# A change to a kernel

A Trainium2 kernel in raw Bass. Each change is traced through the code before it is run; then its result is given, and at the end why.

## The inputs

From the reference program:

~~~python
kernel_name = 'mk_metaformer_d4_conv_nchw256_r4_1cf09a'
~~~

The reference program's inputs, by name, type and shape:

~~~text
x: float32 [16, 64, 16, 16]
L0_conv_conv_up_w: float32 [32, 64, 3, 3]
L0_conv_conv_up_b: float32 [32]
L0_conv_centroids: float32 [32, 64]
L0_conv_upfc_w: float32 [64, 2048]
L0_conv_upfc_b: float32 [64]
L0_conv_t1_w: float32 [64, 128, 1, 1]
L0_conv_t1_b: float32 [64]
L0_conv_t2_w: float32 [64, 64, 1, 1]
L0_conv_t2_b: float32 [64]
L0_ffn_attention_mask: float32 [8, 1, 1, 1024]
L0_ffn_wr: float32 [64, 1]
L0_ffn_br: float32 [1]
L0_ffn_w1: float32 [64, 256]
L0_ffn_b1: float32 [256]
L0_ffn_w2: float32 [256, 64]
L0_ffn_b2: float32 [64]
L1_conv_w1: float32 [32, 64]
L1_conv_w2: float32 [64, 32]
L1_conv_w_enc: float32 [1, 64]
L1_conv_b_enc: float32 [1]
L1_ffn_gate_w: float32 [64, 16]
L1_ffn_gate_b: float32 [16]
L1_ffn_w1: float32 [16, 64, 128]
L1_ffn_w2: float32 [16, 64, 128]
L1_ffn_w3: float32 [16, 128, 64]
L2_conv_wq: float32 [128, 64]
L2_conv_wdw: float32 [64, 1, 3, 3]
L2_conv_wpw: float32 [256, 64]
L2_conv_wout: float32 [64, 128]
L2_conv_bout: float32 [64]
L2_ffn_Wr: float32 [64, 8]
L2_ffn_br: float32 [8]
L2_ffn_ln_g: float32 [8, 64]
L2_ffn_ln_b: float32 [8, 64]
L2_ffn_W1: float32 [8, 64, 256]
L2_ffn_b1: float32 [8, 256]
L2_ffn_W2: float32 [8, 256, 64]
L2_ffn_b2: float32 [8, 64]
L3_conv_w: float32 [64, 64, 3, 3]
L3_ffn_Wr: float32 [64, 8]
L3_ffn_br: float32 [8]
L3_ffn_W1: float32 [8, 64, 128]
L3_ffn_b1: float32 [8, 128]
L3_ffn_W2: float32 [8, 128, 64]
L3_ffn_b2: float32 [8, 64]
L3_ffn_gamma: float32 [64]
L3_ffn_beta: float32 [64]
~~~

## The kernel

This version passes the check below. Parts that the changes do not touch are left out, as marked.

~~~python
from contextlib import ExitStack, contextmanager
import concourse.bass as bass
from concourse import mybir
F32 = mybir.dt.float32
F32R = mybir.dt.float32r
I32 = mybir.dt.int32
ALU = mybir.AluOpType
ACT = mybir.ActivationFunctionType
X_AXIS = mybir.AxisListType.X
P = 128
B, C, H, W = 16, 64, 16, 16
PIX = H * W
TOK = B * PIX
NT = TOK // P
G = 4
TG = NT // G
# ... lines 17 to 19 left out
NCHUNK = TOK // CHUNK
# ... lines 21 to 24 left out
TOPK0 = PIX // 2 - 1
E1, H1 = 16, 128
E2, H2 = 8, 256
# ... lines 28 to 30 left out
def build(nc, a, out):
    ctx = ExitStack()
    with ctx:
# ... lines 34 to 75 left out
        ps = ctx.enter_context(nc.psum_tensor("ps", [P, 8, 512], F32))
# ... lines 77 to 81 left out
        X = sb("X", [P, NT, C])
        XIN = sb("XIN", [P, B // 2, PIX])
# ... lines 84 to 106 left out
        convT = [sb(f"convT{i}", [P, 2, PIX], region="early") for i in range(2)]
# ... lines 108 to 138 left out
        mlp_hid = [sb(f"mlp_hid{i}", [P, 2, PIX], region="early") for i in range(2)]
        mlp_out = [sb(f"mlp_out{i}", [P, 2, PIX], region="early") for i in range(2)]
        wr0 = sb("wr0", [P, 1], region="early")
        wr_slide = sb("wr_slide", [P, 2 * B - 2], region="early")
        br0 = sb("br0", [P, 1])
# ... lines 144 to 147 left out
        wl = sb("wl", [B, PIX], region="early")
        wm = sb("wm", [P, NT])
        tk = sb("tk", [B, PIX + 1], region="early")
# ... lines 151 to 177 left out
        disp_dram = [nc.dram_tensor(f"disp_dram{ne}", [NCHUNK, ne, CHUNK], F32).ap() for ne in (E1, E2)]
# ... lines 179 to 190 left out
        route2 = [route(U[:, :, :], NT, E2)]
# ... lines 192 to 218 left out
        gw_6 = sb("gw_6", [P, E2])
        gw2_6 = sb("gw2_6", [P, 2, E2], F32R)
        b_gw_6 = sb("b_gw_6", [P, E2])
        lng_raw = sb("lng_raw", [E2, P])
        lnb_raw = sb("lnb_raw", [E2, C])
        lng = sb("lng", [P, E2])
        lnb = sb("lnb", [C, E2])
        b1_raw = sb("b1_raw", [2 * E2, P])
        b1_6 = sb("b1_6", [P, 2 * E2])
        b1_t = sb("b1_t", [P, 2 * E2])
        b2_6 = sb("b2_6", [P, E2 // 2])
        w1_raw = sb("w1_raw", [P, E2, H2], region="mid")
        w1_6 = sb("w1_6", [P, 2, E2, H2], F32R, region="mid")
        w1_whole = over("w1_whole", "w1_6", [P, 2, E2, H2])
        w2_6 = sb("w2_6", [P, E2, 2, C], region="late")
# ... lines 234 to 241 left out
        conv_copy = [sb(f"conv_copy{i}", [P, 2, PIX], region="last") for i in range(2)]
# ... lines 243 to 251 left out
        im = [sb(f"im{i}", [B, E3], region="last") for i in range(8)]
        i1 = [sb(f"i1_{i}", [B, 1], region="last") for i in range(4)]
# ... lines 254 to 265 left out
        w1_pick = [sb(f"w1_pick{i}", [P, 2, H3], region="last") for i in range(2)]
        w2_pick = [sb(f"w2_pick{i}", [P, C], region="last") for i in range(8)]
        gelu_buf = [hid_buf[i // 2][:, (i % 2) * PIX:(i % 2 + 1) * PIX] for i in range(8)]
        sum_copy = [sb(f"sum_copy{i}", [P, PIX], region="last") for i in range(2)]
# ... lines 270 to 290 left out
        vlink, plink = vchain.link, pchain.link
# ... lines 292 to 303 left out
        def wwait(eng, key):
            eng.wait_ge(w_loaded[key][0], w_loaded[key][1])
# ... lines 306 to 322 left out
        def consts_pool(pool):
            plink(pool.memset(ident[:, :], 0.0))
            pool.affine_select(out=ident[:, :], in_=ident[:, :], compare_op=ALU.not_equal, fill=1.0, base=0,
# ... lines 326 to 334 left out
        s_cu, s_t, s_fc = [[sem(f"w_{part}_{step}") for step in ("ps", "copied")] for part in ("cu", "t", "fc")]
        def keep_clock(pe, bank, count, tile=None):
            tile = ones if tile is None else tile
            for _ in range(count):
                pe.matmul(ps[:, bank, 0:P], tile[:, :], tile[:, :], start=True, stop=True)
        def xt_tensor(pe):
            pe.wait_ge(s["ident"], 1)
            keep_clock(pe, 2, 5, ident)
# ... lines 343 to 352 left out
        def w0_tensor(pe):
            wwait(pe, "cu")
# ... lines 355 to 358 left out
            wwait(pe, "t1"); wwait(pe, "t2"); wwait(pe, "cent")
# ... lines 360 to 363 left out
            keep_clock(pe, 2, 11, ident)
        def fc_tensor(pe):
            wwait(pe, "fc")
# ... lines 367 to 421 left out
        def ln_norm(act, g, rstd_sem, u_sem, src=X, dst=None, by_dve=TG // 2):
            act.wait_ge(*rstd_sem(g + 1))
            for t in range(by_dve, TG):
                tt = g * TG + t
                last = act.activation(U[:, tt, :] if dst is None else dst[:, t, :], src[:, tt, :], ACT.Identity,
                                      bias=nmr[:, tt:tt + 1], scale=rstd[:, tt:tt + 1])
            last.then_inc(u_sem.sem, 1)
# ... lines 429 to 451 left out
        def chunk_norm(act, i, rstd_sem, u_sem, src=X, dst=U):
            act.wait_ge(*rstd_sem(i + 1))
            for t in range(4):
                one = bass.ds(i * 4 + t, 1)
                last = act.activation(dst[:, one, :], src[:, one, :], ACT.Identity, bias=nmr[:, one], scale=rstd[:, one])
# ... lines 457 to 463 left out
        def ln_norm_vector(dve, g, rstd_sem, u_sem, src=X, dst=None, by_dve=TG // 2):
            if by_dve:
                dve.wait_ge(*rstd_sem(g + 1))
            for t in range(by_dve):
# ... lines 468 to 470 left out
            if by_dve:
# ... lines 472 to 484 left out
        def to_padded(act, bank, xp, qi, done, extra_wait=None):
# ... lines 486 to 490 left out
        sig1 = signals((G, "c0_v c0_var c0_scale c0_xc c0_fs c0_xs c0_lt c0_sub c0_le c0_sa c0_up"),
                       (G, "c0_ft_ps c0_ft c0_xt_ps c0_xp c0_cv_ps c0_cv"),
                       (1, "u_block u_sq u_n2 u_sqrt u_inv u_bc u_share u_tot u_tsq u_upn u_fc u_upv u_v u_vd"),
                       (G, "t_h_ps t_h t_o_ps t_o t_b_ps x1"))
# ... lines 495 to 561 left out
        def c0_scalar(act):
            act.wait_ge(s["consts"], NCONST)
            wwait(act, "b_cu")
# ... lines 565 to 571 left out
            def conv_out(g):
# ... lines 573 to 575 left out
                for r in range(2):
                    last = act.activation(convT[g % 2][:, r, :], ps[:, 2 + r, 0:PIX], ACT.Identity, bias=b_cu[:, :])
# ... lines 578 to 595 left out
        def c0_tensor(pe):
# ... lines 597 to 606 left out
            def conv(g):
                xp = padded_pair[g % 2][:, :, :].rearrange("p q (y x) -> p q y x", x=PADW)
                if g == 0:
                    keep_clock(pe, 2, 2, ident)
# ... lines 611 to 613 left out
                for step in range(5):
                    for part in range(2):
                        t = 5 * part + step
                        if t == 9:
                            continue
                        dy, dx = t // 3, t % 3
                        for q in range(2):
                            for r in range(2):
                                cols = slice((2 * q + part) * K0, (2 * q + part + 1) * K0)
                                last = pe.matmul(ps[cols, 2 + r, 0:PIX], w_cu_t[half(r), t, :],
                                                 xp[half(r), q, dy:dy + H, dx:dx + W], start=(step == 0), stop=(t in (4, 8)))
                last.then_inc(m["c0_cv_ps"].sem, 1)
            def logits_t(g):
# ... lines 627 to 630 left out
                keep_clock(pe, 6, 2, ident)
# ... lines 632 to 655 left out
            for g in range(G + 1):
# ... lines 657 to 660 left out
                if g == G:
                    keep_clock(pe, 1, 8)
                if g >= 1:
                    pool_up(g - 1)
                    if g == G - 1:
                        keep_clock(pe, 1, 3)
                    features(g - 1)
        def u_vector(dve):
# ... lines 669 to 701 left out
            wwait(dve, "b_fc")
# ... lines 703 to 705 left out
            wwait(dve, "b_t1")
# ... lines 707 to 716 left out
        def u_tensor(pe):
            pe.wait_ge(*m["c0_cv"](G))
            fc_tensor(pe)
            keep_clock(pe, 1, 4)
# ... lines 721 to 726 left out
            keep_clock(pe, 1, 3)
# ... lines 728 to 739 left out
            keep_clock(pe, 1, 4)
# ... lines 741 to 750 left out
        def t_tensor(pe):
            def hidden(g):
                if g >= 2:
                    pe.wait_ge(*m["t_h"](g - 1))
                for r in range(2):
                    for q in range(2):
                        last = pe.matmul(ps[half(q), T_HID[g % 2][r], 0:PIX], t1a_t[half(r), :],
                                         tokP[half(r), (2 * g + q) * PIX:(2 * g + q + 1) * PIX], start=True, stop=True)
                last.then_inc(m["t_h_ps"].sem, 1)
            def outp(g):
# ... lines 761 to 763 left out
                for q in range(2):
                    for r in range(2):
                        last = pe.matmul(ps[half(r), 4 + q, 0:PIX], t2_t[half(q), :], mlp_hid[g % 2][half(q), r, :], start=True, stop=True)
                last.then_inc(m["t_o_ps"].sem, 1)
            def back(g):
                pe.wait_ge(*m["t_o"](g + 1))
                if g >= 2:
                    pe.wait_ge(*m["x1"](g - 1))
# ... lines 772 to 775 left out
                last.then_inc(m["t_b_ps"].sem, 1)
# ... lines 777 to 785 left out
        def t_scalar(act):
            act.wait_ge(*m["u_vd"](1))
            wwait(act, "b_t2")
            def first(g):
# ... lines 790 to 792 left out
                for r in range(2):
                    last = act.activation(mlp_hid[g % 2][:, r, :], ps[:, T_HID[g % 2][r], 0:PIX], ACT.Relu, bias=V[:, g, r:r + 1])
                last.then_inc(m["t_h"].sem, 1)
            def second(g):
# ... lines 797 to 799 left out
                for q in range(2):
                    last = act.activation(mlp_out[g % 2][:, q, :], ps[:, 4 + q, 0:PIX], ACT.Relu, bias=b_t2[:, :])
# ... lines 802 to 808 left out
        def t_vector(dve):
            for g in range(G):
                xs = X[:, g * TG:(g + 1) * TG, :]
                dve.wait_ge(*m["t_b_ps"](g + 1))
                dve.tensor_tensor(xs, xs, ps[:, g % 2, :].rearrange("p (t c) -> p t c", c=C), ALU.add).then_inc(m["x1"].sem, 1)
                ln_stats_of(dve, g, m["x1"], m["f_var"])
        sig2 = signals((G, "f_var f_rstd f_xd f_xu f_u f_yb x2 f_y_ps f_y f_yt_ps f_ft_ps f_ft"),
                       (1, "f_tk_ps f_mask f_mt_ps f_wm"), (2 * NCHUNK, "f_h_ps f_h"))
        m.update(sig2)
        def f_sync(sp):
            for h in range(2):
                wdma(sp, "wr0", wr0[h * C:(h + 1) * C, :], a["L0_ffn_wr"])
            wdma(sp, "wr0", br0[:, :], a["L0_ffn_br"].unsqueeze(0).to_broadcast([P, 1]))
# ... lines 822 to 830 left out
        def ln_vector(dve, rstd_sem, u_sem, fs_sem, ps_sem, extra=None, by_dve=TG // 2):
            for g in range(G):
                sl = slice(g * TG, (g + 1) * TG)
                ln_norm_vector(dve, g, rstd_sem, u_sem, by_dve=by_dve)
# ... lines 835 to 839 left out
        def ln_tensor(pe, fs_sem, ps_sem, ft_sem, first_wait=(), then=None, fill=None):
            for g in range(G):
                pe.wait_ge(*fs_sem(g + 1))
                if g >= 1:
                    pe.wait_ge(*ft_sem(2 * g))
                else:
                    for sem_, v in first_wait:
                        pe.wait_ge(*sem_(v))
                transpose_tiles(pe, tok_split[g % 2], (0, 1), ps_sem)
                if fill:
                    fill(pe, g)
                if g >= 1 and then:
                    then(g - 1)
            if then:
                pe.wait_ge(*ft_sem(2 * G))
                then(G - 1)
        def ln_scalar(act, rstd_sem, u_sem, ps_sem, ft_sem, first_wait=(), sums=None, by_dve=TG // 2):
            ln_norm(act, 0, rstd_sem, u_sem, by_dve=by_dve)
            for g in range(G):
                if g + 1 < G:
                    ln_norm(act, g + 1, rstd_sem, u_sem, by_dve=by_dve)
                if g == 0:
                    for sem_, v in first_wait:
                        act.wait_ge(*sem_(v))
                for j in (2 * g, 2 * g + 1):
                    act.wait_ge(*ps_sem(j + 1))
                    if sums is None:
                        act.activation(tokT[:, j * CHUNK:(j + 1) * CHUNK], ps[:, j % 2, :], ACT.Copy).then_inc(ft_sem.sem, 1)
                        continue
                    for r in range(2):
                        src, dst = [x.rearrange("p (h r s) -> p r h s", h=2, r=2)[:, r, :, :]
                                    for x in (ps[:, j % 2, :], tokT[:, j * CHUNK:(j + 1) * CHUNK])]
                        last = act.activation(dst, src, ACT.Copy, accum_out=sums[:, 2 * j + r:2 * j + r + 1])
# ... lines 873 to 895 stand in the diff
            dve.scalar_tensor_tensor(tk[:, 0:PIX], tk[:, 0:PIX], -2.9e38, wl[:, :], ALU.is_le, ALU.mult).then_inc(m["f_mask"].sem, 1)
            v_consts(dve)
            dve.wait_ge(*m["f_mt_ps"](1))
            dve.tensor_copy(wm[:, :].rearrange("p (q h r) -> p q h r", h=2, r=2),
                            ps[:, 7, 0:2 * B].rearrange("p (h q r) -> p q h r", h=2, r=2)).then_inc(m["f_wm"].sem, 1)
            dve.wait_ge(*m["f_wm"](1))
            for g in range(G):
                sl = slice(g * TG, (g + 1) * TG)
                dve.wait_ge(*m["f_yt_ps"](g + 1))
                dve.wait_ge(*m["f_u"](g + 1))
                dve.tensor_tensor(Y[:, sl, :], ps[:, YB[g], :].rearrange("p (t c) -> p t c", c=C), bc(wm[:, sl], C),
                                  ALU.mult).then_inc(m["f_yb"].sem, 1)
                dve.wait_ge(*m["f_yb"](g + 1))
                dve.tensor_tensor(X[:, sl, :], X[:, sl, :], Y[:, sl, :], ALU.add).then_inc(m["x2"].sem, 1)
                ln_stats_of(dve, g, m["x2"], m["v_var"])
            ln_norm_vector(dve, G - 1, m["v_rstd"], m["v_u"])
            dve.sem_inc(m["v_last"].sem, 1)
        def f_weights(dve):
            wwait(dve, "wr0")
            vlink(dve.memset(wr_slide[:, :], 0.0))
            for r in range(2):
                rows = slice(r * C, (r + 1) * C)
                last = dve.tensor_copy(wr_slide[rows, B - 2 + r:B - 1 + r], wr0[rows, :])
            last.then_inc(s_wr, 1)
        s_wr = sem("wr_placed")
        def f_scalar(act):
# ... lines 922 to 932 stand in the diff
            def gelu(u):
                for r in range(2):
                    act.wait_ge(*m["f_h_ps"](2 * u + r + 1))
                    if u >= 4:
                        act.wait_ge(*m["f_y_ps"](u // 2 - 1))
                    act.activation(ffn_hid[u % 4][:, r, :], ps[:, HID0[u % 2] + r, :], ACT.Gelu_apprx_tanh,
                                   bias=b_f1[:, u % 2:u % 2 + 1]).then_inc(m["f_h"].sem, 1)
            def move(g):
                act.wait_ge(*m["f_y_ps"](g + 1))
                if g >= 2:
                    act.wait_ge(*m["f_yt_ps"](g - 1))
                act.activation(ffn_outT[g % 2][:, :], ps[:, 4, :], ACT.Identity, bias=b_f2[:, :]).then_inc(m["f_y"].sem, 1)
            for g in range(G + 1):
                if g < G:
                    gelu(2 * g)
                    gelu(2 * g + 1)
                if g >= 1:
                    move(g - 1)
                if g < G:
                    e1_weights_scalar(act, 2 * g)
                    e1_weights_scalar(act, 2 * g + 1)
        HID0 = (2, 0)
        def f_tensor(pe):
            def pairs(g):
# ... lines 957 to 963 stand in the diff
                if g >= 1:
                    keep_clock(pe, g % 2, 2)
                pe.wait_ge(*m["f_xu"](g + 1))
                pe.wait_ge(*m["f_xd"](g + 1))
                for i in range(4):
                    last = pe.transpose(ps[:, g % 2, i * P:(i + 1) * P], pair(U, g * TG + 2 * i), ident[:, :])
                last.then_inc(m["f_ft_ps"].sem, 1)
            def logits(g):
                if g == 0:
                    pe.wait_ge(s_wr, 1)
                pe.wait_ge(*m["f_ft"](g + 1))
                for q in (2 * g, 2 * g + 1):
                    last = pe.matmul(ps[0:B, 7, 0:PIX], wr_slide[:, B - 2 - 2 * q:2 * B - 2 - 2 * q], tokP[:, q * PIX:(q + 1) * PIX],
                                     start=(q == 0), stop=(q == B // 2 - 1))
                if g == G - 1:
                    last.then_inc(m["f_tk_ps"].sem, 1)
            for g in range(G):
                pairs(g)
# ... lines 982 to 984 left out
            wwait(pe, "f2")
            wwait(pe, "f1")
# ... lines 987 to 1012 left out
            for g in range(G + 1):
# ... lines 1014 to 1016 left out
                if g == G - 1:
                    pe.wait_ge(*m["f_mask"](1))
                    for h in range(2):
                        last = pe.transpose(ps[:, 7, h * B:(h + 1) * B], tk[:, h * P:(h + 1) * P], ident[0:B, 0:B])
# ... lines 1021 to 1040 left out
        def v_consts(dve):
# ... lines 1042 to 1045 left out
            scale = 0.5 / (PIX // 4)
# ... lines 1047 to 1050 left out
            wwait(dve, "wenc")
# ... lines 1052 to 1089 left out
        def v_scalar(act):
            for g in range(G):
                ln_norm(act, g, m["v_rstd"], m["v_u"], by_dve=TG // 2 if g == G - 1 else 0)
            act.wait_ge(*m["v_lg_ps"](1))
            wwait(act, "wenc")
            act.activation(ba[0][:, :, :].rearrange("p b k -> p (b k)"), ps[0:C, 1, 0:C], ACT.Sigmoid,
                           bias=b_enc[:, :]).then_inc(m["v_a"].sem, 1)
# ... lines 1097 to 1099 left out
        def v_tensor(pe):
            wwait(pe, "l1w")
# ... lines 1102 to 1135 left out
        def router_tensor(pe, g, w2, ne, bank, done):
            for t in range(g * TG, (g + 1) * TG):
                at = t * 2 * ne
                last = pe.matmul(ps[:, bank + at // 512, at % 512:at % 512 + 2 * ne], tokT[:, t * P:(t + 1) * P],
                                 w2[:, :, :].rearrange("p h e -> p (h e)"), start=True, stop=True)
            last.then_inc(done.sem, 1)
# ... lines 1142 to 1147 left out
        def router_logits(dve, mm, rts, half, ne, bias, bank, rescale=None):
            rt, tiles = rts[half], NT // len(rts)
            r = [x[:, half * tiles:(half + 1) * tiles] for x in r8]
            dve.wait_ge(*mm["lg_ps"](G // len(rts) * (half + 1)))
# ... lines 1152 to 1156 left out
            vlink(dve.tensor_tensor(rt[0], rt[1], bcm(bias, tiles), ALU.add))
# ... lines 1158 to 1216 left out
        def add_weighed(pool, mm, pairs, between):
            pool.sem_inc(mm["acc"].sem, 1)
# ... lines 1219 to 1241 left out
        e1 = signals((G, "var rstd fs xu"), (2, "dt_ps dt sub exp top"), (G, "lg_ps"), (NCHUNK, "ft_ps ft x"), (N1, "h_ps h2_ps"),
# ... lines 1243 to 1246 left out
        prep = signals((1, "filled moved bias_ps bias att"), (E2, "hi lo"))
# ... lines 1248 to 1258 left out
        def e1_weights_vector(dve):
            dve.wait_ge(s["consts"], NCONST)
            wwait(dve, "gw")
            vlink(dve.tensor_copy(gw2[:, 0, :], gw[:, :]))
            dve.tensor_tensor(gw2[:, 1, :], gw[:, :], gw2[:, 0, :].bitcast(F32), ALU.subtract).then_inc(s_gw, 1)
        def e1_weights_scalar(act, step):
            k, i = step // 4, step % 4
            if step == 0:
                wwait(act, "w12")
# ... lines 1268 to 1275 left out
        def e1_pool(pool):
# ... lines 1277 to 1280 left out
            def between(i, p):
                if i == 0 or (i == 1 and p == 1):
                    e = (PAIRS1 - 1) * i + p - 1
                    pool.wait_ge(*prep["hi"](e + 1))
                    pool.tensor_tensor(w1_6[:, 1, e, :], w1_whole[:, 1, e, :], w1_6[:, 0, e, :].bitcast(F32),
                                       ALU.subtract).then_inc(prep["lo"].sem, 1)
# ... lines 1287 to 1301 left out
            dve.wait_ge(*mm["ta"](i + 2))
            xs = X[:, bass.ts(i, 4), :]
            dve.tensor_tensor(xs, xs, out_sum[:, :, :], ALU.add).then_inc(mm["x"].sem, 1)
        def experts_finish(dve, mm, i):
            experts_sum(dve, mm, i)
            experts_add(dve, mm, i)
            dve.wait_ge(*mm["x"](i + 1))
        AT_WO, AT_B1 = 3 * INNER, 3 * INNER + C
        AT_LNG = AT_B1 + 2 * E2
        AT_LNB = AT_LNG + E2
        def prep_tensor(pe):
            wwait(pe, "datt")
            wwait(pe, "e2s")
            pe.transpose(ps[:, 6, AT_LNG:AT_LNG + E2], lng_raw[:, :], ident[0:E2, 0:E2])
            pe.transpose(ps[0:C, 6, AT_LNB:AT_LNB + E2], lnb_raw[:, :], ident[0:E2, 0:E2])
            pe.transpose(ps[0:C, 6, 0:INNER], wq_raw[:, :], ident[:, :])
            for k in range(2):
# ... lines 1319 to 1335 stand in the diff
            dve.wait_ge(s["ident"], 1)
            for h in range(2):
                hs = slice(h * C, (h + 1) * C)
                dve.tensor_copy(ident2[hs, :], ident[hs, hs])
            dve.tensor_copy(dw_hi[:, :], dw_raw[:, :])
            vlink(dve.tensor_copy(gw2_6[:, 0, :], gw_6[:, :]))
            dve.tensor_tensor(gw2_6[:, 1, :], gw_6[:, :], gw2_6[:, 0, :].bitcast(F32), ALU.subtract)
            vlink(dve.tensor_tensor(dw_lo[:, :], dw_raw[:, :], dw_hi[:, :].bitcast(F32), ALU.subtract))
        def place_tap(dve, t):
            dve.tensor_scalar(wdw[:, t, 0, :], ident2[:, :], dw_hi[:, t:t + 1].bitcast(F32), None, ALU.mult)
            dve.tensor_scalar(wdw[:, t, 1, :], ident2[:, :], dw_lo[:, t:t + 1], None, ALU.mult)
        def prep_vector(dve):
            dve.wait_ge(*prep["filled"](1))
            for h in range(2):
                hs = slice(h * C, (h + 1) * C)
                dve.tensor_copy(wq_t[hs, :], ps[0:C, 6, 0:INNER])
                dve.tensor_copy(wkv[hs, :, :].rearrange("p k i -> p (k i)"), ps[0:C, 6, INNER:3 * INNER])
            dve.tensor_copy(lng[:, :], ps[:, 6, AT_LNG:AT_LNG + E2])
            dve.tensor_copy(lnb[:, :], ps[0:C, 6, AT_LNB:AT_LNB + E2])
            dve.tensor_copy(b1_t[:, :], ps[:, 6, AT_B1:AT_B1 + 2 * E2])
            dve.tensor_copy(wo[:, :], ps[:, 6, AT_WO:AT_WO + C]).then_inc(prep["moved"].sem, 1)
            dve.wait_ge(*prep["moved"](1))
            vlink(dve.tensor_copy(wq[:, 0, :], wq_t[:, :]))
            dve.tensor_tensor(wq[:, 1, :], wq_t[:, :], wq[:, 0, :].bitcast(F32), ALU.subtract).then_inc(prep["att"].sem, 1)
        def prep_scalar(act, e):
            f = e // 2
            if e == 0:
                act.wait_ge(*prep["moved"](1))
                wwait(act, "e2w1")
            if e % 2 == 0:
                act.activation(w1_whole[:, 1, f, :], w1_raw[:, f, :], ACT.Copy, scale=lng[:, f:f + 1])
            else:
                act.activation(w1_6[:, 0, f, :], w1_raw[:, f, :], ACT.Copy, scale=lng[:, f:f + 1]).then_inc(prep["hi"].sem, 1)
        E1_BY_DVE = (0, 0, 0, TG // 2)
        def e1_front(dve, g):
            ln_norm_vector(dve, g, e1["rstd"], e1["xu"], by_dve=E1_BY_DVE[g])
            if g >= 2:
                dve.wait_ge(*e1["ft_ps"](2 * (g - 1)))
            split(dve, tok_split[g % 2], U[:, g * TG:(g + 1) * TG, :], e1["fs"])
        def e1_vector(dve):
# ... lines 1376 to 1378 left out
            dve.sem_inc(mm["m1"].sem, 2)
            dve.sem_inc(mm["w"].sem, 2)
            dve.sem_inc(mm["ta"].sem, 1)
# ... lines 1382 to 1431 left out
        def e1_scalar(act):
            mm = e1
            for g in range(G + 1):
                if g < G:
                    ln_norm(act, g, mm["rstd"], mm["xu"], by_dve=E1_BY_DVE[g])
                if g >= 1:
                    for j in (2 * g - 2, 2 * g - 1):
                        act.wait_ge(*mm["ft_ps"](j + 1))
                        act.activation(tokT[:, j * CHUNK:(j + 1) * CHUNK], ps[:, j % 2, :], ACT.Copy).then_inc(mm["ft"].sem, 1)
            act.sem_inc(mm["act"].sem, 2)
# ... lines 1442 to 1460 left out
        def e1_tensor(pe):
            mm = e1
            pe.wait_ge(s_gw, 1)
            def logits(g):
                if g == 0:
                    pe.wait_ge(*prep["moved"](1))
                if g == 2:
                    pe.wait_ge(*m["x3"](G))
                router_tensor(pe, g, gw2, E1, 6, mm["lg_ps"])
            def fill(pe, g):
                keep_clock(pe, 3, 8 if g == 0 else 3)
            pe.wait_ge(*m["x3"](2))
            keep_clock(pe, 3, 12)
            ln_tensor(pe, mm["fs"], mm["ft_ps"], mm["ft"], then=logits, fill=fill)
# ... lines 1475 to 1484 left out
            pe.sem_inc(mm["o_ps"].sem, 4)
            pe.sem_inc(mm["t_ps"].sem, 1)
            router_transpose(pe, mm, route1, 0, (5, 6))
            wwait(pe, "w3")
# ... lines 1489 to 1517 left out
        sig5 = signals((G, "d_fs d_qe d_qn d_xo x5"), (3, "d_hm"), (2, "d_edge"), (1, "d_cw"),
                       (NCHUNK, "d_var d_rstd d_u d_ft_ps d_xp d_ql_ps d_ql d_qt_ps d_qt d_cv_ps d_kd d_k_ps d_km d_ke d_v_ps d_v d_kt_ps d_kt"),
# ... lines 1520 to 1528 left out
        def hmask_pool(pool):
# ... lines 1530 to 1532 left out
            pool.affine_select(out=hv, in_=hv, compare_op=ALU.is_ge, fill=0.0, base=0, pattern=[[-DH, HEADS], [0, DH]],
                               channel_multiplier=1).then_inc(m["d_hm"].sem, 1)
            pool.wait_ge(*m["d_hm"](2))
            pool.affine_select(out=hv, in_=hv, compare_op=ALU.is_ge, fill=0.0, base=DH - 1, pattern=[[DH, HEADS], [0, DH]],
                               channel_multiplier=-1).then_inc(m["d_hm"].sem, 1)
        ROUND = 1.5 * 2 ** 23
        def quantise(dve, step):
            if step == 0:
                wwait(dve, "cw")
# ... lines 1542 to 1628 left out
        def e2_front(dve, g):
            ln_norm_vector(dve, g, e2["rstd"], e2["xu"])
            if g >= 2:
                dve.wait_ge(*e2["ft_ps"](2 * (g - 1)))
            split(dve, tok_split[g % 2], U[:, g * TG:(g + 1) * TG, :], e2["fs"])
        def d_scalar(act):
# ... lines 1635 to 1656 left out
            def kexp(j):
# ... lines 1658 to 1660 left out
                act.activation(v_tok[j % 2][:, :, :].rearrange("p t c -> p (t c)"), ps[:, 6, :], ACT.Copy).then_inc(m["d_v"].sem, 1)
                act.wait_ge(*m["d_km"](j + 1))
                for r in range(2):
                    b = 2 * j + r
                    last = act.activation(k_exp[j % 2][:, r * PIX:(r + 1) * PIX], ps[:, 5, r * PIX:(r + 1) * PIX], ACT.Exp,
                                          bias=nkm[:, b:b + 1], accum_out=ksum[:, b:b + 1])
# ... lines 1667 to 1686 left out
            wwait(act, "datt")
            for j in range(NCHUNK):
# ... lines 1689 to 1692 left out
                if j % 2 == 1 and j >= 5:
                    ln_norm(act, j // 2 - 2, e2["rstd"], e2["xu"])
        def d_tensor(pe):
# ... lines 1696 to 1721 left out
            def kv(j):
                pe.wait_ge(*m["d_kd"](j + 1))
                if j >= 1:
                    pe.wait_ge(*m["d_ke"](j))
                    pe.wait_ge(*m["d_v"](j))
# ... lines 1727 to 1737 left out
            def ctxm(j):
                pe.wait_ge(*m["d_kt"](j + 1))
                pe.wait_ge(*m["d_v"](j + 1))
# ... lines 1741 to 1746 left out
            def qtr(g):
                if g == G - 1:
                    keep_clock(pe, 0, 8)
# ... lines 1750 to 1754 left out
            keep_clock(pe, 0, 14)
# ... lines 1756 to 1758 left out
            pe.wait_ge(*prep["att"](1))
# ... lines 1760 to 1799 left out
            for j in range(NCHUNK):
                if j + 1 < NCHUNK:
                    att(j + 1)
                if j == 0:
                    keep_clock(pe, 0, 3)
                proj(j)
        retire(e1)
        U2 = 2 * E2
        PAIRS2 = E2 // 2
        EXPERT2 = [t // 4 + PAIRS2 * (t % 4 // 2) for t in range(U2)]
        e2 = signals((G, "var rstd xu once fs"), (G, "lg_ps"), (1, "sub exp top dt_ps dt"), (NCHUNK, "ft_ps ft x"),
# ... lines 1811 to 1813 left out
        def e2_sync(sp):
# ... lines 1815 to 1817 left out
            wdma(sp, "e2s", b_gw_6[:, :], a["L2_ffn_br"].unsqueeze(0).to_broadcast([P, E2]))
# ... lines 1819 to 1823 left out
            for h in range(2):
                wdma(sp, "e2w1", w1_raw[h * C:(h + 1) * C, :, :], a["L2_ffn_W1"].rearrange("e d h -> d e h"))
# ... lines 1826 to 1834 left out
        def e2_pool(pool):
            wwait(pool, "datt")
# ... lines 1837 to 1868 left out
            if u in (4, 6):
                h = (u - 4) // 2
                if h == 0:
                    dve.wait_ge(*m["q_wps"](1))
                last = dve.tensor_copy(cw_t[h * C:(h + 1) * C, 0:8, :], ps[0:C, 7, :].rearrange("p (t o) -> p t o", o=C))
                if h == 1:
                    last.then_inc(m["q_tap"].sem, 1)
            if u == 11:
                dve.wait_ge(*m["q_wps2"](1))
                dve.tensor_copy(cw_t[0:C, 8, :], ps[0:C, 7, 0:C])
                dve.tensor_copy(cw_t[C:P, 8, :], ps[0:C, 7, 0:C]).then_inc(m["q_w"].sem, 1)
        def e2_vector(dve):
            mm = e2
            dve.sem_inc(mm["w"].sem, 2)
            dve.sem_inc(mm["ta"].sem, 1)
            def rescale(dve, r1, r2):
                dve.wait_ge(*mm["once"](G))
# ... lines 1886 to 1895 stand in the diff
                weigh_wait(dve, mm, PAIRS2, s_landed[1], i, p)
                dve.scalar_tensor_tensor(out_acc[:, :] if p == 0 else weighed[p % 2], ps[:, 4 + p % 2, :], b2_6[:, p:p + 1],
                                         disp_all[:, p // 2, p % 2, :], ALU.add, ALU.mult).then_inc(mm["w"].sem, 1)
            def chunk(i, prev):
                for p in range(PAIRS2):
                    if prev is None:
                        for u in range(4 * p, 4 * p + 4):
                            taps_vector(dve, u)
                    if p >= 1:
                        weigh(i, p - 1)
                    elif prev is not None:
                        weigh(prev, PAIRS2 - 1)
                    if prev is None:
                        continue
                    if p == 1:
                        experts_finish(dve, mm, prev)
                        for step in range(STEPS):
                            chunk_stats(dve, prev, X, m["q_var"], step)
            chunk(0, None)
            with vchain.loop(1, NCHUNK, 3) as i:
                chunk(i, i - 1)
            weigh(NCHUNK - 1, PAIRS2 - 1)
            experts_finish(dve, mm, NCHUNK - 1)
            for step in range(STEPS):
                chunk_stats(dve, NCHUNK - 1, X, m["q_var"], step)
        def e2_scalar(act):
            mm = e2
            for g in range(G):
                for j in (2 * g, 2 * g + 1):
                    act.wait_ge(*mm["ft_ps"](j + 1))
# ... lines 1926 to 1934 stand in the diff
                    act.wait_ge(*mm["o_ps"](i * PAIRS2 + (u // 4 + 1)))
                    unit = 2 * EXPERT2[u] + u % 2
                    act.activation(hid_buf[u % 8][:, :], ps[:, u % 4, :], ACT.Gelu, bias=b1_6[:, unit:unit + 1]).then_inc(mm["act"].sem, 1)
                    if u == 7 and prev is None:
                        router_move(act, mm, 0, 6)
                    if u == 15 and prev is not None:
                        chunk_norm(act, prev, m["q_rstd"], m["q_u"])
            chunk(0, None)
            with act.Fori(1, NCHUNK) as i:
# ... lines 1944 to 1954 stand in the diff
                for part in range(2):
                    last = pe.matmul(ps[:, u % 4, :], w1_6[:, part, e, h * P:(h + 1) * P], tokT[:, bass.ts(i, CHUNK)],
                                     start=(part == 0), stop=(part == 1))
                last.then_inc(mm["h_ps"].sem, 1)
            pe.wait_ge(*prep["lo"](E2))
            pe.sem_inc(mm["o_ps"].sem, 2)
            pe.sem_inc(mm["t_ps"].sem, 1)
            def outp(i, p):
                pe.wait_ge(*mm["act"](i * U2 + (4 * p + 8)))
                pe.wait_ge(*mm["w"](i * PAIRS2 + (p + 1)))
                for h in range(2):
                    for r in range(2):
                        u = 4 * p + 2 * r + h
                        last = pe.matmul(ps[r * C:(r + 1) * C, 4 + p % 2, :], w2_6[:, EXPERT2[u], h, :], hid_buf[u % 8][:, :],
                                         start=(h == 0), stop=(h == 1))
                last.then_inc(mm["o_ps"].sem, 1)
# ... lines 1971 to 1977 stand in the diff
                        router_transpose(pe, mm, route2, 0, (6,))
                        wwait(pe, "e2w2")
                        taps_tensor(pe, 1)
                    if p >= 1:
                        outp(i, p - 1)
                    elif prev is not None:
                        outp(prev, PAIRS2 - 1)
                    if p >= 2 and prev is None:
                        taps_tensor(pe, (9, 15)[p - 2])
                    if p == 1 and prev is not None:
                        back(prev)
            def back(i):
                experts_back(pe, mm, PAIRS2, i)
            chunk(0, None)
            for i in range(1, NCHUNK):
                chunk(i, i - 1)
            outp(NCHUNK - 1, PAIRS2 - 1)
# ... lines 1995 to 2006 left out
        def q_scalar(act):
# ... lines 2008 to 2014 left out
            def move(g):
# ... lines 2016 to 2018 left out
                for r in range(2):
                    last = act.activation(conv_copy[g % 2][:, r, :], ps[:, 2 + 2 * (g % 2) + r, 0:PIX], ACT.Copy)
# ... lines 2021 to 2029 left out
        def q_tensor(pe):
# ... lines 2031 to 2041 left out
            def conv(g):
# ... lines 2043 to 2048 left out
                for t in range(9):
                    dy, dx = t // 3, t % 3
                    for r in range(2):
                        for q in range(2):
                            rows, cols = slice(r * C, (r + 1) * C), slice(q * C, (q + 1) * C)
                            last = pe.matmul(ps[cols, 2 + 2 * (g % 2) + r, 0:PIX], cw_t[rows, t, :],
# ... lines 2055 to 2080 left out
        NU = 2 * B
        sig8 = signals((G, "i_var i_rstd i_fs i_u i_xb z_var z_rstd z_u x8 i_ft_ps i_ft"),
                       (1, "i_sum i_mean i_lg_ps i_l i_e i_rw i_ld_ps i_l2 i_e2 i_w i_we i_top i_tr_ps i_tr i_bc_ps i_ready"),
                       (4 + NU, "i_h"), (8 + NU, "i_y_ps"), (NU, "i_h_ps i_ws i_ws2"), (2 + NCHUNK, "i_yc i_t_ps i_z"))
        m.update(sig8)
        CAP = -(-TOK * 5 // 4 // E3)
        def i_sync(sp):
            sp.wait_ge(*m["x5"](G))
            for h in range(2):
                wdma(sp, "i8", wr_8[h * C:(h + 1) * C, :], a["L3_ffn_Wr"])
            wdma(sp, "i8", br_8[:, :], a["L3_ffn_br"].unsqueeze(0).to_broadcast([B, E3]))
            wdma(sp, "i8", gam[:, :], a["L3_ffn_gamma"].unsqueeze(0).to_broadcast([P, C]))
            wdma(sp, "i8", bet[:, :], a["L3_ffn_beta"].unsqueeze(0).to_broadcast([P, C]))
            for h in range(2):
                wdma(sp, "i8", w1_8raw[h * C:(h + 1) * C, :, :], a["L3_ffn_W1"].rearrange("e d f -> d e f"))
            wdma(sp, "i8", w2_8[:, :, :], a["L3_ffn_W2"].rearrange("e f o -> f e o"))
            wdma(sp, "i8", b1_8[:, :], a["L3_ffn_b1"])
            wdma(sp, "i8", b2_8[:, :], a["L3_ffn_b2"])
# ... lines 2099 to 2108 stand in the diff
                ids = pool.value_load(packed[0:1, i // 2:i // 2 + 1], min_val=0, max_val=E3 ** 8 - 1)
                for n in range(4 * (i % 2), 4 * (i % 2) + 4):
                    e = pool.snap((ids >> (3 * n)) & (E3 - 1), min_val=0, max_val=E3 - 1)
                    pool.wait_ge(*m["i_y_ps"](4 * i + 4))
                    u = 4 * i + n % 4
                    pool.tensor_tensor(w2_pick[n][:, :], w2_8[:, bass.ds(e, 1), :].rearrange("p e c -> p (e c)"),
                                       wsel[:, u:u + 1].to_broadcast([P, C]), ALU.mult).then_inc(m["i_ws2"].sem, 1)
            for i in range(NCHUNK):
                picks(i)
                if i in (4, 6):
                    ln_rstd(pool, (i - 4) // 2, 1e-5, m["z_var"], m["z_rstd"])
# ... lines 2120 to 2126 stand in the diff
            vlink(dve.memset(mean8[:, :], 0.0))
            for g in range(G):
                dve.wait_ge(*m["i_rstd"](g + 1))
                if not I_BY_DVE[g]:
                    dve.sem_inc(m["i_fs"].sem, 1)
                    continue
                for t in range(I_BY_DVE[g]):
                    tt = g * TG + t
                    last = dve.tensor_scalar(U[:, tt, :], X[:, tt, :], rstd[:, tt:tt + 1], nmr[:, tt:tt + 1], ALU.mult, ALU.add)
                last.then_inc(m["i_fs"].sem, 1)
            dve.wait_ge(*m["i_sum"](1))
            for r in range(2):
                last = dve.tensor_scalar(mean8[half(r), :].rearrange("p (q r) -> p r q", r=2)[:, r, :], ps[half(r), 3, C:C + B // 2],
                                         1.0 / PIX, None, ALU.mult)
            last.then_inc(m["i_mean"].sem, 1)
            dve.wait_ge(*m["i_lg_ps"](1))
            vlink(dve.tensor_tensor(im[0][:, :], ps[0:B, 3, 0:E3], br_8[:, :], ALU.add))
            vlink(dve.tensor_reduce(i1[0][:, :], im[0][:, :], X_AXIS, ALU.max))
# ... lines 2145 to 2150 left out
            vlink(dve.tensor_scalar(im[4][:, :], ps[0:B, 3, 0:E3], float(PIX), None, ALU.mult))
# ... lines 2152 to 2194 left out
            dve.sem_inc(m["i_z"].sem, 2)
# ... lines 2196 to 2212 left out
            def zout(g):
                sl = slice(g * TG, (g + 1) * TG)
                xc = tok_tmp[g % 2][:, :, :]
                ln_norm_vector(dve, g, m["z_rstd"], m["z_u"], src=U, dst=tok_tmp[g % 2], by_dve=Z_BY_DVE[g])
# ... lines 2217 to 2229 left out
        def i_scalar(act):
# ... lines 2231 to 2233 left out
            ln_norm(act, 0, m["i_rstd"], m["i_u"], by_dve=I_BY_DVE[0])
            for g in range(G):
                if g + 1 < G:
                    ln_norm(act, g + 1, m["i_rstd"], m["i_u"], by_dve=I_BY_DVE[g + 1])
# ... lines 2238 to 2245 left out
            act.sem_inc(m["i_yc"].sem, 2)
            act.sem_inc(m["i_h"].sem, 4)
            def gelu(i):
                for n in range(4):
# ... lines 2250 to 2252 left out
                    act.activation(gelu_buf[4 * (i % 2) + n], ps[:, HB[n], 0:PIX], ACT.Gelu,
                                   bias=b1u[:, k, b:b + 1]).then_inc(m["i_h"].sem, 1)
            def move(i):
                act.wait_ge(*m["i_y_ps"](4 * i + 12))
                act.wait_ge(*m["i_t_ps"](i + 1))
                act.activation(sum_copy[i % 2][:, :], ps[:, SUM[i % 2], 0:PIX], ACT.Identity,
                               bias=b2u[:, i:i + 1]).then_inc(m["i_yc"].sem, 1)
            def znorm_half(g, half):
                if half == 0:
                    act.wait_ge(*m["z_rstd"](g + 1))
                for t in range(4 * half, 4 * half + 4):
                    tt = g * TG + t
                    last = act.activation(tok_tmp[g % 2][:, t, :], U[:, tt, :], ACT.Identity, bias=nmr[:, tt:tt + 1], scale=rstd[:, tt:tt + 1])
                if half == 1:
                    last.then_inc(m["z_u"].sem, 1)
            gelu(0)
            for i in range(1, NCHUNK + 1):
                if i < NCHUNK:
                    gelu(i)
                move(i - 1)
                if i >= 5:
                    znorm_half((i - 5) // 2, (i - 5) % 2)
            for g in (2, 3):
                act.wait_ge(*m["x8"](g - 1))
# ... lines 2277 to 2283 stand in the diff
                if g >= 2:
                    pe.wait_ge(*m["i_ft"](g - 1))
                elif g == 0:
                    pe.wait_ge(*m["q_xp"](G))
                for i in range(4):
                    last = pe.transpose(ps[:, g % 2, i * P:(i + 1) * P], pair(U, g * TG + 2 * i), ident[:, :])
                last.then_inc(m["i_ft_ps"].sem, 1)
                for i in range(4):
# ... lines 2292 to 2304 stand in the diff
            pe.transpose(ps[0:E3, 2, 2 * B:3 * B], im[7][:, :], ident[0:B, 0:B])
            pe.matmul(ps[:, 2, P:P + 4 * B], ones[0:B, :], dia[:, :, :, :].rearrange("p b k v -> p (b k v)"), start=True,
                      stop=True).then_inc(m["i_tr_ps"].sem, 1)
            pe.wait_ge(*m["i_tr"](1))
            pe.matmul(ps[:, 3, 0:2 * B], b1_8[:, :], hotT[:, :, :].rearrange("p k b -> p (k b)"), start=True, stop=True)
            dv = dwT[:, :].rearrange("p (q r) -> p r q", r=2)
            for r in range(2):
                last = pe.matmul(ps[r * C:(r + 1) * C, 3, 2 * B:2 * B + B // 2], b2_8[:, :], dv[:, r, :], start=True, stop=True)
            last.then_inc(m["i_bc_ps"].sem, 1)
            keep_clock(pe, 4, 4)
            pe.wait_ge(*m["i_ready"](1))
            pe.wait_ge(*m["i_ft"](G))
            pe.sem_inc(m["i_y_ps"].sem, 8)
            pe.sem_inc(m["i_t_ps"].sem, 2)
            def hidden(i):
                for n in range(4):
                    k, r = n // 2, n % 2
                    pe.wait_ge(*m["i_ws"](4 * i + n + 1))
                    pe.wait_ge(*m["i_h"](4 * i + n + 1))
                    pe.matmul(ps[:, HB[n], 0:PIX], w1_pick[i % 2][half(r), k, :], tokP[half(r), i * PIX:(i + 1) * PIX],
                              start=True, stop=True).then_inc(m["i_h_ps"].sem, 1)
            def outp(i):
# ... lines 2327 to 2329 left out
                for k in range(2):
                    for r in range(2):
                        first = 4 * (i % 2)
                        pe.matmul(ps[half(r), SUM[i % 2], 0:PIX], w2_pick[first + 2 * r + k][:, :], gelu_buf[first + 2 * k + r], start=(k == 0),
# ... lines 2334 to 2371 left out
        def _(sp):
# ... lines 2373 to 2380 left out
            router_store(sp, e2, E2, range(0, 1), 0, s_stored[1])
            for i in range(NCHUNK):
                if i == 1:
                    router_store(sp, e2, E2, range(1, NCHUNK), 0, s_stored[1])
                router_load(sp, e2, E2, i, s_landed[1])
# ... lines 2386 to 2454 left out
~~~

## The check

Each version is built for the chip and then run in the instruction-level simulator with its race detector on. The run must end, and the outputs must be finite and agree with the reference within bounds. A version can fail by a data race, a semaphore race, a deadlock, NaN or inf, wrong values, a read of memory that it has not written, or a refusal by the build. The simulator fills memory that was never written with NaN and refuses most reads of bytes that still belong to an earlier tile.

## Change 1, to the kernel above

~~~diff
--- before.py
+++ after.py
@@ -873,23 +873,27 @@
                     last.then_inc(ft_sem.sem, 1)
         def f_pool(pool):
             ln_pool(pool, 1e-5, m["f_var"], m["f_rstd"])
+            pool.wait_ge(*m["f_xu"](G))
+            pool.wait_ge(*m["f_xd"](G))
             for g in range(G):
                 sl = slice(g * TG, (g + 1) * TG)
-                pool.wait_ge(*m["f_xu"](g + 1))
-                pool.wait_ge(*m["f_xd"](g + 1))
                 pool.tensor_tensor(X[:, sl, :], X[:, sl, :], U[:, sl, :], ALU.add).then_inc(m["f_u"].sem, 1)
         YB = (6, 5, 6, 5)
+        F_BY_DVE = (0, 0, TG // 2, TG // 2)
         def f_vector(dve):
             for g in range(G):
                 dve.wait_ge(*m["f_rstd"](g + 1))
-                for t in range(TG // 2):
+                if not F_BY_DVE[g]:
+                    dve.sem_inc(m["f_xd"].sem, 1)
+                    continue
+                for t in range(F_BY_DVE[g]):
                     tt = g * TG + t
                     last = dve.tensor_scalar(U[:, tt, :], X[:, tt, :], rstd[:, tt:tt + 1], nmr[:, tt:tt + 1], ALU.mult, ALU.add)
                 last.then_inc(m["f_xd"].sem, 1)
             dve.memset(tk[:, PIX:PIX + 1], 3.0e38)
             dve.wait_ge(*m["f_tk_ps"](1))
+            dve.tensor_scalar(tk[:, 0:PIX], ps[0:B, 7, 0:PIX], br0[0:B, :], None, ALU.add)
             vlink(dve.tensor_scalar(wl[:, :], ps[0:B, 7, 0:PIX], br0[0:B, :], None, ALU.add))
-            vlink(dve.tensor_copy(tk[:, 0:PIX], wl[:, :]))
             for i in range((TOPK0 + 1) // 8):
                 vlink(dve.max(m8[:, :], tk[:, :]))
                 vlink(dve.match_replace(tk[:, :], m8[:, :], tk[:, :], -3.0e38))
@@ -922,11 +926,11 @@
             def pairs(g):
                 act.wait_ge(*m["f_ft_ps"](g + 1))
                 act.activation(tokP[:, g * CHUNK:(g + 1) * CHUNK], ps[:, g % 2, :], ACT.Copy).then_inc(m["f_ft"].sem, 1)
-            ln_norm(act, 0, m["f_rstd"], m["f_xu"])
+            ln_norm(act, 0, m["f_rstd"], m["f_xu"], by_dve=F_BY_DVE[0])
             act.wait_ge(*m["t_h_ps"](G))
             for g in range(G):
                 if g + 1 < G:
-                    ln_norm(act, g + 1, m["f_rstd"], m["f_xu"])
+                    ln_norm(act, g + 1, m["f_rstd"], m["f_xu"], by_dve=F_BY_DVE[g + 1])
                 pairs(g)
             wwait(act, "f2")
             wwait(act, "b_f2")
@@ -957,7 +961,7 @@
                 if g >= 2:
                     pe.wait_ge(*m["f_ft"](g - 1))
                 elif g == 0:
-                    pe.wait_ge(*m["x1"](G - 1))
+                    pe.wait_ge(*m["x1"](G - 2))
                     keep_clock(pe, 0, 11)
                     pe.wait_ge(*m["x1"](G))
                     pe.wait_ge(*m["t_h"](G))
@@ -1319,17 +1323,13 @@
                 pe.transpose(ps[0:C, 6, (1 + k) * INNER:(2 + k) * INNER], wkv_raw[:, k, :], ident[:, :])
             pe.transpose(ps[:, 6, AT_WO:AT_WO + C], wo_raw[:, :], ident[0:C, 0:C])
             pe.transpose(ps[:, 6, AT_B1:AT_B1 + 2 * E2], b1_raw[:, :], ident[0:2 * E2, 0:2 * E2]).then_inc(prep["filled"].sem, 1)
-        def bias_tensor(pe, g):
-            if g >= 2:
-                return
-            if g == 0:
-                wwait(pe, "e2w1")
-                pe.wait_ge(*m["d_v"](NCHUNK))
-            for u in range(g * E2, (g + 1) * E2):
+        def bias_tensor(pe):
+            wwait(pe, "e2w1")
+            pe.wait_ge(*m["d_v"](NCHUNK))
+            for u in range(2 * E2):
                 last = pe.matmul(ps[:, 6, u:u + 1], w1_raw[0:C, u // 2, (u % 2) * P:(u % 2 + 1) * P],
                                  lnb[:, u // 2:u // 2 + 1], start=True, stop=True)
-            if g == 1:
-                last.then_inc(prep["bias_ps"].sem, 1)
+            last.then_inc(prep["bias_ps"].sem, 1)
         def prep_taps(dve):
             wwait(dve, "datt")
             wwait(dve, "e2s")
@@ -1886,10 +1886,11 @@
                 vlink(dve.tensor_tensor(r8[6][:, :], vpe[:, :], rstd[:, :], ALU.mult))
                 vlink(dve.tensor_tensor(r8[7][:, :], r8[6][:, :], rn[:, :], ALU.mult))
                 vlink(dve.tensor_tensor(r1, r1, bc(r8[7][:, :], E2), ALU.mult))
-            dve.wait_ge(*prep["bias_ps"](1))
-            dve.tensor_tensor(b1_6[:, :], b1_t[:, :], ps[:, 6, 0:2 * E2], ALU.add).then_inc(prep["bias"].sem, 1)
             router_logits(dve, mm, route2, 0, E2, b_gw_6[:, :], 7, rescale)
             for step in range(TOP2_STEPS):
+                if step == 6:
+                    dve.wait_ge(*prep["bias_ps"](1))
+                    dve.tensor_tensor(b1_6[:, :], b1_t[:, :], ps[:, 6, 0:2 * E2], ALU.add).then_inc(prep["bias"].sem, 1)
                 router_top2(dve, mm, route2, 0, E2, step)
             wwait(dve, "e2b")
             def weigh(i, p):
@@ -1926,9 +1927,9 @@
                     act.activation(tokT[:, j * CHUNK:(j + 1) * CHUNK], ps[:, j % 2, :], ACT.Copy).then_inc(mm["ft"].sem, 1)
                 if g + 2 < G:
                     ln_norm(act, g + 2, mm["rstd"], mm["xu"])
-            act.wait_ge(*prep["bias"](1))
             act.sem_inc(mm["act"].sem, 4)
             router_scalar(act, mm, route2, 0)
+            act.wait_ge(*prep["bias"](1))
             def chunk(i, prev):
                 for u in range(U2):
                     act.wait_ge(*mm["h_ps"](i * U2 + (u + 1)))
@@ -1944,11 +1945,7 @@
                 chunk(i, i - 1)
         def e2_tensor(pe):
             mm = e2
-            def fill(pe, g):
-                bias_tensor(pe, g)
-                if g:
-                    keep_clock(pe, 2, 3)
-            ln_tensor(pe, mm["fs"], mm["ft_ps"], mm["ft"], then=lambda g: router_tensor(pe, g, gw2_6, E2, 7, mm["lg_ps"]), fill=fill)
+            ln_tensor(pe, mm["fs"], mm["ft_ps"], mm["ft"], then=lambda g: router_tensor(pe, g, gw2_6, E2, 7, mm["lg_ps"]))
             def hidden(i, u):
                 e, h = EXPERT2[u], u % 2
                 pe.wait_ge(*mm["act"](i * U2 + (u + 1)))
@@ -1971,7 +1968,8 @@
             def chunk(i, prev):
                 for p in range(PAIRS2):
                     if p == 1 and prev is None:
-                        keep_clock(pe, 5, 10)
+                        bias_tensor(pe)
+                        keep_clock(pe, 5, 4)
                     for u in range(4 * p, 4 * p + 4):
                         hidden(i, u)
                     if p == 1 and prev is None:
@@ -2099,10 +2097,10 @@
         def i_pool(pool):
             ln_pool(pool, 1e-5, m["i_var"], m["i_rstd"])
             wwait(pool, "i8")
+            pool.wait_ge(*m["i_fs"](G))
+            pool.wait_ge(*m["i_u"](G))
             for g in range(G):
                 sl = slice(g * TG, (g + 1) * TG)
-                pool.wait_ge(*m["i_fs"](g + 1))
-                pool.wait_ge(*m["i_u"](g + 1))
                 pool.tensor_tensor(X[:, sl, :], X[:, sl, :], bcm(bet[:, :], TG), ALU.add).then_inc(m["i_xb"].sem, 1)
             pool.wait_ge(*m["i_tr"](1))
             def picks(i):
@@ -2120,7 +2118,7 @@
             for g in (2, 3):
                 ln_rstd(pool, g, 1e-5, m["z_var"], m["z_rstd"])
         Z_BY_DVE = (0, 0, TG // 2, TG // 2)
-        I_BY_DVE = (0, 0, TG // 2, TG // 2)
+        I_BY_DVE = (0, TG // 2, TG // 2, TG // 2)
         HB, SUM, BACK = (2, 3, 4, 5), (6, 1), (7, 0)
         def i_vector(dve):
             wwait(dve, "i8")
@@ -2277,7 +2275,7 @@
                 ln_norm(act, g, m["z_rstd"], m["z_u"], src=U, dst=tok_tmp[g % 2], by_dve=Z_BY_DVE[g])
         def i_tensor(pe):
             for g in range(G):
-                keep_clock(pe, 4, 3)
+                keep_clock(pe, 4, 12 if g == 0 else 2)
                 pe.wait_ge(*m["i_u"](g + 1))
                 if I_BY_DVE[g]:
                     pe.wait_ge(*m["i_fs"](g + 1))
@@ -2292,13 +2290,12 @@
                     at = C + 2 * g + i // 2
                     last = pe.matmul(ps[:, 3, at:at + 1], pair(U, g * TG + 2 * i), ones[:, 0:1], start=(i % 2 == 0), stop=(i % 2 == 1))
             last.then_inc(m["i_sum"].sem, 1)
-            keep_clock(pe, 4, 3)
             pe.wait_ge(*m["i_mean"](1))
             wwait(pe, "i8")
             pe.matmul(ps[0:B, 3, 0:E3], mean8[:, :], wr_8[:, :], start=True, stop=True).then_inc(m["i_lg_ps"].sem, 1)
             pe.wait_ge(*m["i_rw"](1))
             pe.matmul(ps[0:B, 3, 0:E3], ones[0:B, 0:B], im[3][:, :], start=True, stop=True).then_inc(m["i_ld_ps"].sem, 1)
-            keep_clock(pe, 4, 20)
+            keep_clock(pe, 4, 10)
             pe.wait_ge(*m["i_top"](1))
             for k in range(2):
                 pe.transpose(ps[0:E3, 2, k * B:(k + 1) * B], hot[:, k, :], ident[0:B, 0:B])
~~~

### Trace

1. Hunks, in order.
   - f_pool: the `f_xu` and `f_xd` waits move before the loop, at G.
   - F_BY_DVE = (0, 0, 4, 4): ACT normalises all of U groups 0 and 1, and DVE does `sem_inc(m["f_xd"].sem, 1)` for those groups.
   - f_vector: `tk` is filled straight from PSUM bank 7, before `wl`.
   - f_scalar: `ln_norm` gets by_dve from F_BY_DVE.
   - f_tensor: the wait before `keep_clock(pe, 0, 11)` (bank 0) falls from `x1(G - 1)` to `x1(G - 2)`.
   - bias_tensor: one call, 16 columns of bank 6; prep sems `bias_ps` and `bias`.
   - e2_vector: `b1_6` is formed at top-2 step 6.
   - e2_scalar: the `bias` wait goes after `router_scalar`.
   - e2_tensor: fill is removed, and bias_tensor plus `keep_clock(pe, 5, 4)` run at p == 1 of chunk 0.
   - i_pool: waits hoisted to G. I_BY_DVE = (0, 4, 4, 4). i_tensor keep_clock counts on bank 4 change.

2. f_pool. TOK = 4096, NT = 32, G = 4, TG = 8. Could waiting for `f_xu` 4 and `f_xd` 4 close a cycle? ACT produces `f_xu` after `f_rstd` (Pool, complete before the new waits), `t_h_ps(4)` and PE's `f_ft_ps`. PE needs `f_xu`, `f_xd`, `f_ft`, and DVE needs `f_rstd`. None of these printed lines waits on `f_u`, whose printed waiter is DVE's much later `dve.wait_ge(*m["f_u"](g + 1))`. There is no cycle, and each group's X and U are covered by larger waits than before.

3. F_BY_DVE. At g=0 and g=1 DVE waits `f_rstd`, increments, and continues; `f_xd` goes 1, 2. At g=2 it runs tiles 16 to 19 and the last one increments to 3; at g=3 the count reaches 4. The bare increments are all issued before the instruction-attached ones. Could a bare one stand in for unfinished work? In groups 0 and 1 DVE does no work, so values 1 and 2 promise nothing, and 3 and 4 need the completions of groups 2 and 3. ACT runs `range(0, 8)` for groups 0 and 1, and `last.then_inc(u_sem.sem, 1)` comes once per group. Its new tiles 0 to 3 sit behind `act.wait_ge(*rstd_sem(g + 1))`, as do tiles 4 to 7. PE takes both `f_xu(g+1)` and `f_xd(g+1)` before transposing.

4. `tk` from PSUM: `dve.tensor_scalar(tk[:, 0:PIX], ps[0:B, 7, 0:PIX], br0[0:B, :], None, ALU.add)` has one PSUM input, a pointer scalar in SBUF and an SBUF output, all fp32. It is legal for VectorE. Its value equals the old copy of `wl`. Does `max` read `tk` too early? The Trainium skill's PSUM page states that VectorE's queue is strict FIFO, and its VectorE page warns that a same-engine read after a write needs a semaphore or an intervening op. Here the linked `wl` instruction stands between the write and `max`. The `memset` of column 256 is in the same position. Closed.

5. f_tensor bank 0. The lines are:
   `pe.wait_ge(*m["x1"](G - 2))`
   `keep_clock(pe, 0, 11)`
   `pe.wait_ge(*m["x1"](G))`.
   keep_clock issues `pe.matmul(ps[:, bank, 0:P], ..., start=True, stop=True)`, which overwrites columns 0 to 127 of bank 0 on all partitions.
   Who reads bank 0 then? t_vector runs `dve.tensor_tensor(xs, xs, ps[:, g % 2, :]...)` and increments `x1`. So g=0 reads bank 0 (x1=1), g=1 bank 1 (x1=2), g=2 bank 0 (x1=3) and g=3 bank 1 (x1=4). The last read of bank 0 is confirmed only at x1 = 3. The old bound, G-1 = 3, was exactly that. The new bound is 2, which confirms g=0 and g=1 only.

6. Does another wait on PE supply x1 >= 3 first? In `back(g)` the printed wait is `if g >= 2: pe.wait_ge(*m["x1"](g - 1))`: x1(1) for g=2 and x1(2) for g=3. So PE has already seen 2 after back(3), and the new wait adds nothing. `hidden` waits for `t_h` and `back` for `t_o`; both come from ACT, and the printed lines of t_scalar do not wait on `x1`. Lines 761 to 763, 772 to 775 and 777 to 785 are left out, but the recycling they serve is shown by the printed waits. The following `x1(G)` and `t_h(G)` waits come after the 11 matmuls.

7. Schedule: back(2) fills bank 0 and raises `t_b_ps` to 3; back(3) waits x1 = 2 and `t_o(4)`, writes bank 1, and PE goes on to keep_clock. DVE may at that moment be at g=2, reading all 512 columns of bank 0, or still in `ln_stats_of` for g=1, before that read. Nothing orders the TensorE write after the DVE read. The two share columns 0 to 127 and every quadrant, so this is a bank conflict and an overwrite of the group-2 result. The Trainium skill's PSUM page says that the hardware neither arbitrates nor stalls such a pair, and that PSUM is to be semaphore-guarded by bank × quadrant, not by address. This suspicion stays open as a fault.

8. bias_tensor. The p=0 hidden units need `act` 1 to 4, given by `act.sem_inc(mm["act"].sem, 4)`, now ahead of the `bias` wait. PE therefore reaches p=1, writes bank 6 and raises `bias_ps` to 1; DVE forms `b1_6` at step 6; ACT starts its gelus after that; hidden(0, 4) needs `act` 5 and follows the bias on PE. No cycle shows in printed lines, provided TOP2_STEPS exceeds 6; its definition is left out. `router_transpose` into bank 6 comes after hidden(0, 4..7), whose `act` counts need gelus that follow `bias`, so DVE's read of bank 6 is finished. `w1_raw` is covered by the e2w1 wait, and the former bank-6 reader by `d_v(NCHUNK)`. `lnb` precedes `prep["att"](1)`, which PE takes in d_tensor.

9. The i hunks. I_BY_DVE has its only zero at g=0, so the bare `i_fs` increment again comes first and the counts are 1 to 4. PE waits `i_fs(g+1)` where the entry is nonzero, now g=1 too, and ACT's by_dve uses the same tuple. The hoisted Pool waits concern `i_fs` and `i_u`, and no printed producer of those waits on `i_xb`. The keep_clock calls stay on bank 4: the first keeps its place with 12 matmuls for 3, and the others shrink or vanish. Nothing new is accessed there.

10. Weighing. Step 5 is the only fault, and it holds on every run as a missing order: the highest `x1` value PE has waited for before overwriting bank 0 is 2, while the reader finishes at 3. Wrong sums in X could follow if the overlap really happens, but the race detector should object first, at the `keep_clock(pe, 0, 11)` matmuls against DVE's x1 add for g=2. The remaining doubt is an unseen PE wait in the omitted t_tensor lines. The forecast is a data race.

Verdict before the run: it fails with a data race (chance of passing: 7 in 100).

### Result

The version failed with a data race.

~~~text
PsumBankConflict: PSUM bank conflict (core 0): DVE READ(ps) and the earlier PE WRITE(ps) both use PSUM bank 0, partitions 0-31, and nothing orders them: the earlier instruction is PE instruction #403 and engine DVE is only synchronized with PE instructions through #388.
Prior Instruction I-5919 :  PE Matmult out=[dt.float32@ps_set:[[4096, 128], [1, 128]]] in=[dt.float32@ones_50_set:[[128, 128], [1, 128]], dt.float32@ones_50_set:[[128, 128], [1, 128]]] start_tensor_calc=True stop_tensor_calc=True tile_size=(128, 128) tile_position=(0, 0) 
Current Instruction I-3073 : DVE TensorTensor wait:S[t_b_ps]>=3 out=[dt.float32@X_54_set+1024:[[2048, 128], [1, 512]]] in=[dt.float32@X_54_set+1024:[[2048, 128], [1, 512]], dt.float32@ps_set:[[4096, 128], [1, 512]]] op=AluOpType.add  update:S[x1]++1
~~~

## Trying a fix

Step 5 found it. PE Matmult #403 is a `keep_clock(pe, 0, 11)` matmul on bank 0; the DVE TensorTensor at `X_54_set+1024` is group 2's add, and DVE is synchronized only through PE #388. The writer needs `x1` at 3 before it writes bank 0, so `x1(G - 1)` returns.

~~~diff
--- before.py
+++ after.py
@@ -962,5 +962,5 @@
                     pe.wait_ge(*m["f_ft"](g - 1))
                 elif g == 0:
-                    pe.wait_ge(*m["x1"](G - 2))
+                    pe.wait_ge(*m["x1"](G - 1))
                     keep_clock(pe, 0, 11)
                     pe.wait_ge(*m["x1"](G))
~~~

With `x1` at 3, group 2's add has finished reading bank 0 before the filler matmuls write it, and group 3's add reads bank 1. DVE reaches 3 from `back(2)`, which PE has already issued, so the wait closes no cycle. The patch adds no semaphore count and no space. What remains is a fault hidden behind this one, most likely in the later bias move or in `w1_raw` being read longer, where left-out lines decide. A pass is likely. Chance of passing: 84 in 100.

The patched version passed the check.

The pass confirms that `x1` at 3 orders group 2's read of bank 0 before the filler matmuls; the patched version was not run on a chip. The patch cures the fault without surplus order. It gives up one part of the change, the earlier start of the 11 matmuls beside that add. The bias move, the two Pool hoists and the new DVE shares passed together and were not tested alone.

## Why change 1 failed

The rule is order per PSUM bank and 32-partition quadrant: a TensorE write may start only once the other engine's earlier access to the same bank and quadrant is confirmed, whatever columns are shared. Here the matmuls and the add use all four quadrants. It comes from the PSUM page and the message. Before the change `x1(G - 1)`, that is 3, protected bank 0.

A chip's results could be wrong: the page says overlapping access raises `PSUM_COLLISION` with wrong reads, and even without overlap the matmuls can overwrite columns 0 to 127 of the g=2 result before DVE reads them.

The trace in hindsight. The forecast was right. Steps 5 to 7 decided it, by the true cause.

In step 2, "larger waits" is too strong, since group 3's waits already stood at G and are unchanged.

Step 10 left open a wait in the omitted t_tensor lines; the message closes it, since nothing orders the pair. Step 8 rested on the omitted TOP2_STEPS. The patched version passed with every other hunk in place, which settles that for the simulator, along with the remaining doubts of steps 2 to 4, 8 and 9.

To carry over. When a wait before warm-up matmuls is lowered, find the last reader of the PSUM bank they overwrite and the semaphore count that confirms that read. With two banks used in turn, a count one lower ends at a read of the other bank and leaves the last read of this one unconfirmed.
